# Routed window attention with MLP, then modulated deformable convolution

A Trainium2 kernel in raw Bass, and a series of changes to it. Each change is traced through the code, then its result is given.

The kernel works on 16 images, and each middle pass of `body` interleaves the attention and MLP stages of one image with the deformable convolution of the image before it, over 28 row-pair tiles of 9 slots each. SP issues the DMAs between DRAM and SBUF, PE does the matmuls into PSUM, ACT and DVE do the pointwise work, and Pool prepares the row weights and adds the residual. For tiles whose `flag` is set, Pool also runs `general`, which gathers samples by indirect DMA. Buffers such as `xb`, `pxy`, `ub` and `hats` are rings of two or four slots. Engines are ordered by semaphores whose awaited counts `cnt` computes from the image and the step, and dependent instructions on one engine are separated by `drain`.

## The inputs

The reference program's inputs, by name, type and shape:

~~~text
x: float32 [16, 128, 56, 56]
L0_conv_pos_w: float32 [128, 1, 3, 3]
L0_conv_pos_b: float32 [128]
L0_conv_ln1_g: float32 [128]
L0_conv_ln1_b: float32 [128]
L0_conv_qkv_w: float32 [128, 384]
L0_conv_qkv_b: float32 [384]
L0_conv_lepe_w: float32 [128, 1, 5, 5]
L0_conv_lepe_b: float32 [128]
L0_conv_wo_w: float32 [128, 128]
L0_conv_wo_b: float32 [128]
L0_conv_ln2_g: float32 [128]
L0_conv_ln2_b: float32 [128]
L0_conv_mlp_w1: float32 [128, 384]
L0_conv_mlp_b1: float32 [384]
L0_conv_mlp_w2: float32 [384, 128]
L0_conv_mlp_b2: float32 [128]
L1_conv_feat_s: float32 [2, 128, 64, 64]
L1_conv_w_atten: float32 [128, 128]
L1_conv_w_fsm: float32 [128, 128]
L1_conv_w_off: float32 [128, 256]
L1_conv_w_offmask: float32 [216, 128, 3, 3]
L1_conv_b_offmask: float32 [216]
L1_conv_w_dcn: float32 [128, 128, 3, 3]
L1_conv_b_dcn: float32 [128]
~~~

## The kernel

This version passes the check below. Parts that the changes do not touch are left out, as marked.

~~~python
from contextlib import ExitStack
import numpy as np
import concourse.bass as bass
from concourse import mybir
F32 = mybir.dt.float32
U32 = mybir.dt.uint32
ALU = mybir.AluOpType
ACT = mybir.ActivationFunctionType
AX = mybir.AxisListType
B, C, H, W = 16, 128, 56, 56
NIMG = B
PIX = H * W
HEADS, HD, NWIN, WS, TOPK = 4, 32, 7, 8, 4
P2, W2 = NWIN * NWIN, WS * WS
BAND = WS * W
NB = NWIN
HID = 3
SCALE = float(C) ** -0.5
SH, SW = 64, 64
G, KK, CG = 8, 9, 16
S = G * KK
XP = 64
NT = H // 2
TP = 2 * XP
WR = 6
SPLIT = False
CP = 4
CPG = 3
Q = CPG * 3
NS = 2 * CP
GP = CP * CPG
GS = 2 * GP
NG = 3
MID = (WR - 1) / 2.0
OFW = (H + 2) * XP + 2
PADX, PADR = W + 2, H + 2
FXR = H + 6
MROWS = PADX * G * PADR
MAGIC = 12582912.0
LOWEST = -80.0
ORDER = [(s // KK, s % KK) for s in range(S)]
NSL = NT * Q
OM, PXT, VT, WD, WYH = 0, 2, (3, 4, 6), 7, 2
PXS, BC = 5, (6, 6, 8)
# ... lines 45 to 47 left out
SWIN = 3
BSL = NWIN * SWIN
# ... lines 50 to 52 left out
NKV = 4
NOSB = 8
KV_USES = [len(range(s, P2, NKV)) for s in range(NKV)]
PIECE = (0, 0, 1, 1, 2, 2, 2)
PIECES = ((0, 2), (2, 4), (4, 7))
FXP = ((2, 16), (16, 31), (31, 45), (45, 60))
FXT = tuple(-(-max(a - 7, 0) // 2) for a, _ in FXP)
FXF = tuple((b - 1) // 2 + 1 for _, b in FXP)
CONSTS = {}
def const_layout():
    at = 0
    for name, n in (("ident", 128), ("fold", 64), ("mean", 128), ("centre", 128), ("posadd", 3 * S), ("kyrow", S),
                    ("gidx", S), ("ibase", B), ("rows", WR), ("xneg", 1), ("mid", 1), ("valid", 1), ("eps", 1),
                    ("wres", 4 * H), ("wbat", 2 * B)):
        CONSTS[name] = (at, n)
        at += n
    return at
NCONST = const_layout()
def resize_matrix(n_in, n_out):
    inv = np.float32(n_in / n_out)
    kscale = max(inv, np.float32(1.0))
    at = (np.arange(n_out, dtype=np.float32) + np.float32(0.5)) * inv - np.float32(0.5)
    x = np.abs(at[None, :] - np.arange(n_in, dtype=np.float32)[:, None]) / kscale
    w = np.maximum(np.float32(0), np.float32(1) - x)
    return (w / w.sum(0, keepdims=True)).astype(np.float32)
def constants():
    c = np.zeros((128, NCONST), np.float32)
    def put(name, v):
        a, n = CONSTS[name]
        c[:, a:a + n] = v
    p = np.arange(128)
    half, x = p // XP, p % XP
    k = np.array([k for _, k in ORDER])
    g = np.array([g for g, _ in ORDER])
    put("ident", np.eye(128))
    put("fold", np.concatenate([np.eye(64), np.eye(64)], 0))
    put("mean", 1.0 / C)
    put("centre", np.eye(128) - 1.0 / C)
    dy = np.broadcast_to((2 + half * (not SPLIT))[:, None], (128, S))
    put("posadd", np.concatenate([dy, x[:, None] + (k % 3 - 1)[None], np.zeros((128, S))], 1))
    put("kyrow", (k // 3 - 3)[None] + (half if SPLIT else 0 * half)[:, None])
    put("gidx", (PADR * G + g * PADR + 1)[None])
    put("ibase", (np.arange(B) * MROWS)[None])
    put("rows", np.arange(WR)[None])
    put("xneg", -x[:, None])
    put("mid", -MID)
    put("valid", (x < W)[:, None])
    put("eps", 1e-6)
    m = resize_matrix(SH, H)
    wres = np.zeros((4, H), np.float32)
    for y in range(H):
        for t in range(4):
# ... lines 105 to 111 left out
def build(nc, a, out):
    fmap = nc.dram_tensor("map_columns", (NIMG * MROWS, CG), F32, kind="Internal").ap()
    fm5 = fmap.rearrange("(i x g r) c -> i x g r c", x=PADX, g=G, r=PADR)
    fup = nc.dram_tensor("feat_up", (NIMG, C, PIX), F32, kind="Internal").ap()
    qd = nc.dram_tensor("q_windows", (P2, C, W2), F32, kind="Internal").ap()
    kd = nc.dram_tensor("k_windows", (P2, C, W2), F32, kind="Internal").ap()
    vd = nc.dram_tensor("v_windows", (P2, W2, C), F32, kind="Internal").ap()
    xdd = nc.dram_tensor("x_after_mlp", (NIMG, C, PIX), F32, kind="Internal").ap()
    pxd = nc.dram_tensor("sample_columns", (4, S, TP), F32, kind="Internal").ap()
    with ExitStack() as ctx:
        def sb(name, shape, dt=F32, c=ctx):
            return c.enter_context(nc.sbuf_tensor(name, shape, dt))
        def sem(name):
            return ctx.enter_context(nc.semaphore(name))
        hb = [ctx.enter_context(nc.psum_tensor(f"windows{n}", [128, 2, 512], F32)) for n in range(2)]
        bs, bv_, bm, bp = [ctx.enter_context(nc.psum_tensor(n, [128, 512], F32))
# ... lines 128 to 130 left out
        def const(name):
            at, n = CONSTS[name]
            return cst[:, at:at + n] if at < nmain else csu[:, at - nmain:at - nmain + n]
        tctx = ExitStack()
        csu = sb("csu", [128, NCONST - nmain], c=tctx)
# ... lines 136 to 158 left out
        def col(n):
            return cols[:, n:n + 1]
# ... lines 161 to 196 left out
        flag = sb("flag", [1, 4], U32)
        wy = [sb(f"wy{s}", [128, S, WR]) for s in range(2)]
        prod = sb("prod", [128, GS, WR, CG])
        val = [sb(f"val{s}", [128, S * CG]) for s in range(2)]
        valt = sb("valt", [128, KK, TP])
# ... lines 202 to 295 left out
        block = ctx.enter_context(nc.Block())
        def hold(eng, name):
            eng.sem_inc(s_hold[name], 1)
        def image(i):
            return i if isinstance(i, int) else i[0] if i[1] == 0 else i[0] + i[1]
        def after(i, n):
            return i + n if isinstance(i, int) else (i[0], i[1] + n)
        def cnt(i, each, n):
            return i * each + n if isinstance(i, int) else i[0] * each + (i[1] * each + n)
        def wait(eng, s, n):
            if not (isinstance(n, int) and n <= 0):
                eng.wait_ge(s, n)
        def band(t, b):
            return t[:, b * BAND:(b + 1) * BAND]
        def rows_of(b):
            return lambda t: t.rearrange("p (r w c) -> p r w c", r=WS, c=WS)
        def win(t):
            return t.rearrange("p (w r c) -> p r w c", w=NWIN, c=WS)
        def tile_of(di, xi, t):
            return (di, t) if t < NT else (xi, t - NT)
        def upto(i, t):
            n = cnt(i, NT, t)
            return min(n, NIMG * NT) if isinstance(n, int) else n
        def qkv_step(n):
            m = n - Q0
            if 0 <= m < NB * QS and m % QS in STEP:
                return m // QS, STEP.index(m % QS)
            return None, None
        def post_step(n):
            m = n - P0
            if 0 <= m < NB * BSL and m % BSL <= 9:
                return m // BSL, m % BSL
            return None, None
        def offset_step(n):
            m = n - O0
            if 0 <= m < 2 * NB:
                return m // 2, m % 2
            return None, None
# ... lines 334 to 342 left out
        def conv_rows(t):
            return lambda k: (2 * t + k // 3) * XP + k % 3
        @block.sync
        def _(sp):
# ... lines 347 to 354 left out
            def map_store(i, s, n):
                sp.wait_ge(s_up, n + 1)
                sp.dma_start(fup[bass.ds(i, 1)].rearrange("a p n -> p (a n)"), fdense[s][:]).then_inc(s_fup[s], 16)
                for e in range(2):
                    sp.wait_ge(s_tev[e], n * 7 + 7)
                sp.dma_start(fm5[bass.ds(i, 1), 1:1 + W].rearrange("i x g r c -> (i x) (g r c)"),
                             fst[s][:].rearrange("p g r c -> p (g r c)")).then_inc(s_tst[s], 16)
# ... lines 362 to 375 left out
            for dst, src in loads:
                sp.dma_start(dst, src).then_inc(s_w, 16)
            def load_x(i):
                sp.dma_start(xpad[:, 2:2 + H, 2:2 + W], a["x"][bass.ds(image(i), 1)].rearrange(
                    "a p (h w) -> p (a h) w", w=W)).then_inc(s_xin, 16)
            def qkv_stores(i, b):
                w0 = b * NWIN
                sp.wait_ge(s_q, cnt(i, NB, b + 1))
                sp.dma_start(qd[w0:w0 + NWIN].rearrange("w p n -> p w n"),
                             qb[b % 2][:].rearrange("p (w n) -> p w n", w=NWIN)).then_inc(s_qst[b % 2], 16)
                sp.wait_ge(s_k, cnt(i, NB, b + 1))
                sp.dma_start(kd[w0:w0 + NWIN].rearrange("w p n -> p w n"),
                             kb[b % 2][:].rearrange("p (w n) -> p w n", w=NWIN)).then_inc(s_kst[b % 2], 16)
                sp.wait_ge(s_v, cnt(i, NB, b + 1))
                sp.dma_start(vd[w0:w0 + NWIN].rearrange("w n c -> n w c"), vb[:]).then_inc(s_vst, 16)
            def select(i):
                sp.wait_ge(s_ix, cnt(i, 1, 1))
                sp.dma_start(sel[:], ix8[0:P2, 0:TOPK]).then_inc(s_sel, 16)
                for s in range(2):
                    n = (NB + 1 - s) // 2
                    sp.wait_ge(s_qst[s], cnt(i, 16 * n, 16 * n))
                    hold(sp, "sp")
                    sp.wait_ge(s_kst[s], cnt(i, 16 * n, 16 * n))
                    hold(sp, "sp")
                sp.wait_ge(s_vst, cnt(i, 16 * NB, 16 * NB))
            def queries(i, b, part):
                j0, j1 = ((0, 4), (4, NWIN))[part]
                if b:
                    sp.wait_ge(s_sc, cnt(i, P2, (b - 1) * NWIN + j1))
                for h in range(HEADS):
                    sp.dma_start(qbd[h * HD:(h + 1) * HD, j0:j1, h, :],
                                 qd[b * NWIN + j0:b * NWIN + j1, h * HD:(h + 1) * HD].rearrange("w p n -> p w n")
                                 ).then_inc(s_qbd[part], 16)
            def keys_values(i, w):
                s = w % NKV
                if w >= NKV:
                    sp.wait_ge(s_pv, cnt(i, P2, w - NKV + 1))
                hold(sp, "sp")
                for m in range(TOPK):
                    v = sp.value_load(sel[0:1, w * TOPK + m:w * TOPK + m + 1], min_val=0, max_val=P2 - 1)
                    sp.dma_start(ksel[s][:, m * W2:(m + 1) * W2],
                                 kd[bass.ds(v, 1)].rearrange("a p n -> p (a n)")).then_inc(s_kv[s], 16)
                    sp.dma_start(vsel[s][(m % 2) * 64:(m % 2) * 64 + 64, m // 2, :],
                                 vd[bass.ds(v, 1)].rearrange("a n c -> n (a c)")).then_inc(s_kv[s], 16)
            def feat_up_band(i, b):
                sp.wait_ge(s_xm, cnt(i, NB, NB))
                if b >= 2:
                    sp.wait_ge(s_p6, cnt(i, NB, b - 1))
                hold(sp, "sp")
                sp.dma_start(ub[b % 2], fup[bass.ds(image(i), 1), :, b * BAND:(b + 1) * BAND].rearrange(
                    "a p n -> p (a n)")).then_inc(s_ub[b % 2], 16)
            def x_slot(i, n):
                if n == 0 and i == 0:
                    load_x(0)
                b, k = qkv_step(n - QS)
                if k == 0:
                    qkv_stores(i, b)
                if n == R0 + 1:
                    select(i)
                    for part in range(2):
                        queries(i, 0, part)
                    sp.wait_ge(s_sel, cnt(i, 16, 16))
                for w in range(P2):
                    if n == max(A0 + SWIN * (w - 2), R0 + 1):
                        keys_values(i, w)
                for b in range(1, NB):
                    for part, j in enumerate((3, 6)):
                        if n == A0 + SWIN * ((b - 1) * NWIN + j) + 1:
                            queries(i, b, part)
                b, k = post_step(n)
                if k == 9:
                    sp.wait_ge(s_xm, cnt(i, NB, b + 1))
                    hold(sp, "sp")
                    sp.dma_start(xdd[bass.ds(image(i), 1), :, b * BAND:(b + 1) * BAND].rearrange("a p n -> p (a n)"),
                                 band(xw, b)).then_inc(s_xst, 16)
                if n == P0 + 6 * BSL + 2:
                    sp.wait_ge(s_ol, cnt(i, NB, NB))
                    hold(sp, "sp")
                    load_x(after(i, 1))
                for b in range(NB):
                    if n == (O0 - 2 if b < 2 else O0 + 2 * (b - 2) + 2):
                        feat_up_band(i, b)
            def map_piece(i, p, done):
                wait(sp, s_win, done)
                hold(sp, "sp")
                r0, r1 = FXP[p]
                for h in range(2):
                    sp.dma_start(fx[XP * h:XP * h + W, :, r0:r1, :].rearrange("p g r c -> p g (r c)"),
                                 fm5[bass.ds(image(i), 1), 1:1 + W, :, r0 - 2:r1 - 2, :].rearrange(
                                     "a x g r c -> (a x) g (r c)")).then_inc(s_fx[p], 16)
            def load_tile(i, t):
                sp.wait_ge(s_xst, cnt(i, 16 * NB, 16 * NB))
                hold(sp, "sp")
                wait(sp, s_ost[t % 4], cnt(i, 16 * NT // 4, 16 * (t // 4)))
                hold(sp, "sp")
                sp.dma_start(xb[t % 4][:].rearrange("p h w -> p (h w)"),
                             xdd[bass.ds(image(i), 1), :, 2 * t * W:2 * (t + 1) * W].rearrange("a p n -> p (a n)")
                             ).then_inc(s_xl[t % 4], 16)
            def store_tile(i, t):
                sp.wait_ge(s_fin, cnt(i, NT, t + 1))
                hold(sp, "sp")
                sp.dma_start(out[bass.ds(image(i), 1), :, 2 * t:2 * t + 2, :].rearrange("a p h w -> p (a h w)"),
                             xb[t % 4][:].rearrange("p h w -> p (h w)")).then_inc(s_ost[t % 4], 16)
            def store_columns(i, t):
                sp.wait_ge(s_pxc, cnt(i, NT, t + 1))
                sp.dma_start(pxd[t % 4], pxs[t % 2][:]).then_inc(s_pst[t % 2], 16)
            def spread_columns(i, t, g):
                sp.wait_ge(s_pst[t % 2], cnt(i, 16 * NT // 2, 16 * (t // 2 + 1)))
                hold(sp, "sp")
                wait(sp, s_win, cnt(i, 2 * Q * NT, 2 * (Q * (t - 2) + CPG * (g + 1))))
                v = pxd[t % 4].rearrange("(k a j) n -> a k j n", a=2, j=CP)
                for h in range(2):
                    sp.dma_start(hats[XP * h:XP * h + W, t % 2, g].rearrange("p (k j) n -> p k (j n)", j=CP),
                                 v[h, CPG * g:CPG * (g + 1)].rearrange("k j n -> k (j n)").partition_broadcast(W)
                                 ).then_inc(s_hb[(t % 2) * NG + g], 16)
            def body(xi, di):
                for t in range(NT):
                    for q in range(Q):
                        n = t * Q + q
                        if di is not None:
                            if q == 0:
# ... lines 497 to 499 left out
                            if q == 1:
                                if t >= 2:
                                    store_tile(di, t - 2)
                                elif not (isinstance(di, int) and di == 0):
                                    store_tile(after(di, -1), t - 2 + NT)
                        if xi is not None:
                            if q == 0 and t in FXF[0:3]:
                                p = FXF.index(t)
                                map_piece(xi, p, 0 if di is None else cnt(di, 2 * Q * NT, 2 * Q * t))
                            x_slot(xi, n)
                        fi, ft = tile_of(di, xi, t + 2)
# ... lines 511 to 520 left out
                body((i, 0), (i, -1))
            body(None, NIMG - 1)
            for t in range(NT - 2, NT):
                store_tile(NIMG - 1, t)
            for s in range(4):
                sp.wait_ge(s_ost[s], 16 * NIMG * NT // 4)
            sp.wait_ge(s_xin, 16 * (NIMG + 1))
        @block.gpsimd
        def _(pool):
            def bound_masks(i, t):
                m = pxy[t % 4][:, 2 * S:3 * S]
                pool.wait_ge(s_pxy, cnt(i, NT, t + 1))
                hold(pool, "pool")
                pool.tensor_scalar(m, m, LOWEST, None, ALU.max).then_inc(s_cl, 1)
            def row_distances(i, t):
                wait(pool, s_wm, cnt(i, NT * Q, Q * (t - 1)))
                pool.wait_ge(s_pxy, cnt(i, NT, t + 1))
                pool.tensor_tensor(wy[t % 2][:], pxy[t % 4][:, 0:S].unsqueeze(2).to_broadcast([128, S, WR]),
                                   const("rows").unsqueeze(1).to_broadcast([128, S, WR]), ALU.subtract).then_inc(s_wa, 1)
            def row_weights(i, t):
                pool.wait_ge(s_msk, cnt(i, NT, t + 1))
                pool.wait_ge(s_wh, cnt(i, NT, t + 1))
                pool.tensor_tensor(wy[t % 2][:], wy[t % 2][:],
                                   pxy[t % 4][:, 2 * S:3 * S].unsqueeze(2).to_broadcast([128, S, WR]),
                                   ALU.mult).then_inc(s_wy, 1)
            def finish(i, t):
                pool.wait_ge(s_rt, cnt(i, NT, t + 1))
                pool.wait_ge(s_xl[t % 4], cnt(i, 16 * NT // 4, 16 * (t // 4 + 1)))
                x = xb[t % 4][:]
                pool.tensor_tensor(x, x, rt[t % 2][:].rearrange("p (h w) -> p h w", w=XP)[:, :, 0:W],
                                   ALU.add).then_inc(s_fin, 1)
            def general(i, t):
                pool.wait_ge(s_val, cnt(i, NG * NT, NG * (t + 1)))
                pool.wait_ge(s_fl, cnt(i, NT, t + 1))
                hold(pool, "pool")
                f = pool.value_load(flag[0:1, t % 4:t % 4 + 1], min_val=0, max_val=1)
                with pool.If(f > 0):
# ... lines 558 to 568 left out
                    pool.tensor_scalar(gfl[:], gfl[:], -MAGIC, None, ALU.add)
                    pool.drain()
                    gtf = gw[:].rearrange("p s x y -> p (s x y)")[:, 0:2 * S]
                    pool.tensor_tensor(gtf, gfl[:], gpos[:], ALU.subtract)
                    pool.drain()
                    pool.tensor_scalar(gtf, gtf, 0.0, None, ALU.is_gt)
                    pool.drain()
                    pool.tensor_tensor(gfl[:], gfl[:], gtf, ALU.subtract)
                    pool.drain()
                    pool.tensor_scalar(gfl[:], gfl[:], float(H - 1), None, ALU.min)
                    pool.drain()
                    pool.tensor_tensor(gpos[:], gpos[:], gfl[:], ALU.subtract)
                    pool.drain()
                    pool.tensor_scalar(gfl[:, S:], gfl[:, S:], float(G * PADR), None, ALU.mult)
                    pool.drain()
                    pool.tensor_tensor(gfl[:, 0:S], gfl[:, 0:S], gfl[:, S:], ALU.add)
                    pool.drain()
                    pool.tensor_tensor(gfl[:, 0:S], gfl[:, 0:S], const("gidx"), ALU.add)
                    pool.drain()
                    for x in range(2):
                        for y in range(2):
                            pool.tensor_scalar(gix[:, :, x, y], gfl[:, 0:S], gib[:, 0:1], float(x * G * PADR + y),
                                               ALU.add, ALU.add)
                    m = p[:, 2 * S:3 * S]
                    pool.tensor_tensor(gw[:, :, 1, 1], gpos[:, 0:S], m, ALU.mult)
                    pool.drain()
                    pool.tensor_tensor(gw[:, :, 1, 0], m, gw[:, :, 1, 1], ALU.subtract)
                    pool.drain()
                    lx = gpos[:, S:].unsqueeze(2).to_broadcast([128, S, 2])
                    pool.tensor_tensor(gw[:, :, 0], gw[:, :, 1], lx, ALU.mult)
                    pool.drain()
                    pool.tensor_tensor(gw[:, :, 0], gw[:, :, 1], gw[:, :, 0], ALU.subtract)
                    pool.drain()
                    pool.tensor_tensor(gw[:, :, 1], gw[:, :, 1], lx, ALU.mult)
                    pool.drain()
                    for n in range(S // 8):
                        for s in range(8):
                            for x in range(2):
                                for y in range(2):
                                    pool.indirect_dma_start(
                                        gbuf[:, s, x, y], None, fmap,
                                        bass.IndirectOffsetOnAxis(ap=gix[:, 8 * n + s, x, y:y + 1], axis=0)
                                    ).then_inc(s_fb, 16)
                        pool.wait_ge(s_fb, 32 * 16)
                        hold(pool, "pool")
                        pool.inc_swdge_sem([s_fb], [32 * 16], mode="sub")
                        g = gbuf[:].rearrange("p s x y c -> p (s x y) c")
# ... lines 616 to 624 left out
            def body(xi, di):
                for t in range(NT):
                    if di is not None:
                        if t:
                            general(di, t - 1)
                        elif not (isinstance(di, int) and di == 0):
                            general(after(di, -1), NT - 1)
                    ni, nt = tile_of(di, xi, t + 1)
# ... lines 633 to 639 left out
                    if di is not None:
                        if t:
                            finish(di, t - 1)
                        elif not (isinstance(di, int) and di == 0):
                            finish(after(di, -1), NT - 1)
            pool.wait_ge(s_mz, 1)
# ... lines 646 to 653 left out
        def _(pe):
# ... lines 655 to 669 left out
            for m in range(3):
                pe.matmul(bm[:, m:m + 1], wqkv[:, m * C:(m + 1) * C], col(B1), start=True, stop=True)
            for m in range(HID):
                mm = pe.matmul(bm[:, 3 + m:4 + m], w1[:, m * C:(m + 1) * C], col(B2), start=True, stop=True)
            mm.then_inc(s_fold, 1)
            def qkv_bank(i, b, m):
# ... lines 676 to 683 left out
                elif m in (2, 3):
                    pe.wait_ge(s_xe, cnt(i, 3 * NB, 3 * b + m - 1))
                else:
                    pe.wait_ge((s_q, s_k, s_vc)[m - 4], cnt(i, NB, b + 1))
                return (bp, bs)[(7 * b + m) % 2]
            def qkv_matmul(i, b, k):
                if k == 0:
# ... lines 691 to 693 left out
                    pe.wait_ge(s_pos, cnt(i, 3, PIECE[b] + 1))
                    pe.matmul(bank[:, 0:BAND], const("centre"), band(xw, b), start=True, stop=True).then_inc(s_u, 2)
                elif k == 1:
                    bank = qkv_bank(i, b, 1)
                    pe.wait_ge(s_xe, cnt(i, 3 * NB, 3 * b + 1))
                    pe.matmul(bank[:, 0:BAND], const("mean"), t2[:], start=True, stop=True).then_inc(s_u, 2)
                elif k == 2:
                    for m in range(2):
                        bank = qkv_bank(i, b, 2 + m)
                        pe.wait_ge(s_y, cnt(i, NB, b + 1))
                        pe.matmul(bank[:, 0:BAND], wqkv[:, m * C:(m + 1) * C], yw[:],
                                  start=True, stop=True).then_inc(s_u, 2)
                else:
                    bank = qkv_bank(i, b, 4)
                    pe.matmul(bank[:, 0:BAND], wqkv[:, 2 * C:], yw[:], start=True, stop=True).then_inc(s_u, 2)
                    bank = qkv_bank(i, b, 5)
                    for j in range(4):
                        mm = pe.matmul(bank[0:64, j * C:(j + 1) * C], yw[:, j * W2:(j + 1) * W2], wqkv[:, 2 * C:],
                                       start=True, stop=True)
                    mm.then_inc(s_u, 2)
            def qkv_matmul_last(i, b):
                bank = qkv_bank(i, b, 6)
                for j in range(4, NWIN):
                    mm = pe.matmul(bank[0:64, (j - 4) * C:(j - 3) * C], yw[:, j * W2:(j + 1) * W2], wqkv[:, 2 * C:],
                                   start=True, stop=True)
                mm.then_inc(s_u, 2)
            def route(i):
                pe.wait_ge(s_v, cnt(i, NB, NB))
                pe.wait_ge(s_qm, cnt(i, NB, NB))
                pe.matmul(bp[0:P2, 0:P2], qm[:], km[:], start=True, stop=True).then_inc(s_lg, 1)
            def scores(i, w):
                s, b, j = w % NKV, w // NWIN, w % NWIN
# ... lines 726 to 736 left out
            def turn(i, w):
                pe.wait_ge(s_ex, cnt(i, P2, w + 1))
                for h in range(2):
                    for m in range(2):
                        mm = pe.transpose(bs[:, (2 * h + m) * 128:(2 * h + m + 1) * 128],
                                          pr[:, h, m * 128:(m + 1) * 128], ident)
                mm.then_inc(s_tr, 1)
            def pv(i, w):
                pe.wait_ge(s_pt, cnt(i, P2, w + 1))
                for h in range(2):
                    for m in range(2):
                        mm = pe.matmul(bs[:, h * W2:(h + 1) * W2], pt[:, h, m, :],
                                       vsel[w % NKV][:, m, h * W2:(h + 1) * W2], start=(m == 0), stop=(m == 1))
                mm.then_inc(s_pv, 1)
            def post(i, b, k):
# ... lines 752 to 761 left out
                elif k == 1:
                    pe.wait_ge(s_ol, cnt(i, NB, b + 1))
                    pe.matmul(bp[:, 0:BAND], wo[:], ol[:], start=True, stop=True).then_inc(s_po, 1)
                elif k == 2:
                    pe.wait_ge(s_xa, cnt(i, NB, b + 1))
                    pe.matmul(bp[:, 0:BAND], const("centre"), band(xw, b), start=True, stop=True).then_inc(s_po, 1)
                elif k == 3:
                    pe.wait_ge(s_c2, cnt(i, NB, b + 1))
                    pe.matmul(bp[:, 0:BAND], const("mean"), t2[:], start=True, stop=True).then_inc(s_po, 1)
                elif k in (4, 5, 6):
                    m = k - 4
                    if m == 0:
                        pe.wait_ge(s_z2, cnt(i, NB, b + 1))
                    else:
                        pe.wait_ge(s_hc, cnt(i, 2 * HID * NB, 2 * (HID * b + m)))
                    pe.matmul(bp[:, 0:BAND], w1[:, m * C:(m + 1) * C], yw[:], start=True, stop=True).then_inc(s_po, 1)
                elif k == 8:
                    pe.wait_ge(s_gl, cnt(i, NB, b + 1))
# ... lines 780 to 782 left out
            def gate(i):
                pe.wait_ge(s_pl, cnt(i, 1, 1))
                pe.matmul(bp[:, 0:1], watt[:], pool1[:, 0:1], start=True, stop=True).then_inc(s_gm, 1)
            def offset_features(i, b, k):
                if k == 0:
                    pe.wait_ge(s_gw, cnt(i, 1, 1))
                    if b:
                        pe.wait_ge(s_of, cnt(i, NB, b))
                    pe.matmul(bp[:, 0:BAND], wfg[:], band(xw, b), start=True, stop=True).then_inc(s_p5, 1)
                else:
                    per = 16 * ((NB + 1 - b % 2) // 2)
                    pe.wait_ge(s_ub[b % 2], cnt(i, per, 16 * (b // 2 + 1)))
                    pe.wait_ge(s_fa, cnt(i, NB, b + 1))
                    pe.matmul(bp[:, 0:BAND], woff[:, 0, :], t1[:], start=True, stop=False)
                    pe.matmul(bp[:, 0:BAND], woff[:, 1, :], ub[b % 2], start=False, stop=True).then_inc(s_p6, 1)
            def offsets(i, t):
                pe.wait_ge(s_of, cnt(i, NB, min((2 * t + 2) // WS, NB - 1) + 1))
# ... lines 800 to 805 left out
            def turn_columns(i, t):
# ... lines 807 to 811 left out
                pe.wait_ge(s_vm, cnt(i, NT, t + 1))
                pe.matmul(bm[0:1, 472:473], vmx[:], const("valid"), start=True, stop=True).then_inc(s_fm, 1)
            def windows(i, t, q):
                if q == 0:
# ... lines 816 to 845 left out
            def deform(i, t):
                pe.wait_ge(s_ve, cnt(i, NG * NT, NG * t + NG))
                wait(pe, s_rt, cnt(i, NT, t))
                pe.wait_ge(s_fl, upto(i, t + 4))
                for k in range(KK):
                    mm = pe.matmul(bm[:, 216:344], wdcn[:, k, :], valt[:, k, :], start=(k == 0), stop=(k == KK - 1))
                mm.then_inc(s_do, 1)
            def x_first(i, n):
                m = n - A0
                if 0 <= m < SWIN * P2 and m % SWIN == 0:
                    scores(i, m // SWIN)
                if 0 <= m < SWIN * P2 and m % SWIN == 2:
                    pv(i, m // SWIN)
# ... lines 859 to 910 left out
            def map_copy(n, r):
                act.wait_ge(s_tmm, n * 14 + r + 1)
                act.activation(fst[n % 2][:, :, 1 + 4 * r:5 + 4 * r, :].rearrange("p g r c -> p r g c"),
                               bs[0:W].rearrange("p (r g c) -> p r g c", r=4, g=G), ACT.Copy).then_inc(s_tev[0], 1)
# ... lines 915 to 972 left out
            def v_last(i, b):
                bank = (bp, bs)[(7 * b + 6) % 2]
                act.wait_ge(s_u, cnt(i, 2 * 49, 2 * (7 * b + 7)))
                act.activation(vb[:, 4:NWIN, :], bank[0:64, 0:3 * C].rearrange("p (w c) -> p w c", c=C),
                               ACT.Copy).then_inc(s_v, 1)
            def exps(i, w):
                act.wait_ge(s_mx, cnt(i, P2, w + 1))
                for h in range(2):
                    ex = act.activation(pr[:, h, :], bs[:, h * 256:(h + 1) * 256], ACT.Exp,
                                        bias=nmx[w % 2][:, h:h + 1], accum_out=sm[w % 2][:, h:h + 1])
                ex.then_inc(s_ex, 1)
            def copy_turned(i, w):
                act.wait_ge(s_tr, cnt(i, P2, w + 1))
                act.activation(pt[:].rearrange("p h m q -> p (h m q)"), bs[:], ACT.Copy).then_inc(s_pt, 1)
# ... lines 987 to 1004 left out
            def gate(i):
                act.wait_ge(s_gm, cnt(i, 1, 1))
                act.activation(pool1[:, 1:2], bp[:, 0:1], ACT.Relu)
                act.drain()
                act.activation(pool1[:, 2:3], pool1[:, 1:2], ACT.Exp, scale=-1.0).then_inc(s_ge, 1)
# ... lines 1010 to 1020 left out
            def column_hats(i, t, q):
                g = q // CPG
                act.wait_ge(s_hb[(t % 2) * NG + g], cnt(i, 32 * NT // 2, 32 * (t // 2 + 1)))
                v = hats[:, t % 2, g, (q % CPG) * CP:(q % CPG + 1) * CP, :].rearrange("p j n -> p (j n)")
                act.activation(v, v, ACT.Abs, bias=const("xneg"))
                act.drain()
                act.activation(v, v, ACT.Relu, scale=-1.0, bias=1.0).then_inc(s_hat, 1)
            def copy_columns(i, t):
                wait(act, s_pst[t % 2], cnt(i, 16 * NT // 2, 16 * (t // 2)))
                act.wait_ge(s_px, cnt(i, NT, t + 1))
                act.activation(pxs[t % 2][:], bv_[0:S, 384:512], ACT.Copy).then_inc(s_pxc, 1)
            def outside(i, t):
                act.wait_ge(s_pxy, cnt(i, NT, t + 1))
                wait(act, s_fm, cnt(i, NT, t))
                act.activation(tmpf[:], pxy[t % 4][:, 0:S], ACT.Abs, bias=const("mid"))
                act.drain()
                act.activation(tmpf[:], tmpf[:], ACT.Relu, bias=const("mid"), accum_out=vmx[:]).then_inc(s_vm, 1)
# ... lines 1038 to 1045 left out
            def row_hats(i, t):
                v = wy[t % 2][:].rearrange("p s r -> p (s r)")
                act.wait_ge(s_wa, cnt(i, NT, t + 1))
                act.activation(v, v, ACT.Abs)
                act.drain()
                act.activation(v, v, ACT.Relu, scale=-1.0, bias=1.0).then_inc(s_wh, 1)
            def copy_samples(i, t, g):
                wait(act, s_do, cnt(i, NT, t))
                act.wait_ge(s_vt, cnt(i, NG * NT, NG * t + g + 1))
                act.activation(valt[:, 3 * g:3 * g + 3, :].rearrange("p k q -> p (k q)"), bv_[:, 0:384],
                               ACT.Copy).then_inc(s_ve, 1)
            def relu(i, t):
                act.wait_ge(s_do, cnt(i, NT, t + 1))
                wait(act, s_fin, cnt(i, NT, t - 1))
                act.activation(rt[t % 2][:], bm[:, 216:344], ACT.Relu, bias=col(BD)).then_inc(s_rt, 1)
            def x_slot(i, n):
                m = n - A0
                if 0 <= m < SWIN * P2 and m % SWIN == 0:
                    exps(i, m // SWIN)
                b, k = qkv_step(n)
                if k is not None:
                    qkv(i, b, k)
                if n == Q0 + NB * QS:
                    v_last(i, NB - 1)
                b, k = post_step(n)
                if k is not None:
                    post(i, b, k)
                if n == G0 + 1:
                    gate(i)
                b, k = offset_step(n)
                if k is not None:
                    offset_features(i, b, k)
                if 0 <= m < SWIN * P2 and m % SWIN == 1:
                    copy_turned(i, m // SWIN)
# ... lines 1080 to 1112 left out
        def _(dve):
# ... lines 1114 to 1158 left out
            def map_copies(n):
                if n >= 2:
                    dve.wait_ge(s_tst[n % 2], 16 * (n // 2))
                for r in range(1, NT // 2, 2):
                    dve.wait_ge(s_tmm, n * 14 + r + 1)
                    dve.tensor_copy(fst[n % 2][:, :, 1 + 4 * r:5 + 4 * r, :].rearrange("p g r c -> p r g c"),
                                    bp[0:W].rearrange("p (r g c) -> p r g c", r=4, g=G)).then_inc(s_tev[1], 1)
# ... lines 1166 to 1187 left out
            def pos_taps(i, n):
# ... lines 1189 to 1191 left out
                for k in (4, 0, 1, 2, 3, 5, 6, 7, 8)[3 * j:3 * j + 3]:
                    y, x = k // 3, k % 3
                    v = xpad[:, 1 + y + b0 * WS:1 + y + b1 * WS, 1 + x:1 + x + W]
                    if k == 4:
# ... lines 1196 to 1198 left out
                        last = dve.tensor_scalar(o, v, posw[:, 4:5], col(POSB), ALU.mult, ALU.add)
                    else:
                        dve.drain()
                        last = dve.scalar_tensor_tensor(out=o, in0=v, scalar=posw[:, k:k + 1], in1=o,
# ... lines 1203 to 1225 left out
            def maxes(i, w):
                dve.wait_ge(s_sc, cnt(i, P2, w + 1))
                dve.tensor_reduce(nmx[w % 2][:], bs[:].rearrange("p (h k) -> p h k", h=2),
                                  AX.X, ALU.max, negate=True).then_inc(s_mx, 1)
            def scale_heads(i, w):
                if w >= NOSB:
# ... lines 1232 to 1241 left out
            def lepe(i, b, k):
# ... lines 1243 to 1245 left out
                if k == 0:
                    if b == 0:
                        dve.wait_ge(s_vc, cnt(i, NB, NB))
                    else:
                        dve.wait_ge(s_po, cnt(i, 8 * NB, 8 * (b - 1) + 2))
                    dve.tensor_scalar(olv, v, lepw[:, 0:1], col(LB), ALU.mult, ALU.add)
                else:
                    dve.drain()
                    dve.scalar_tensor_tensor(out=olv, in0=v, scalar=lepw[:, k:k + 1], in1=olv,
                                             op0=ALU.mult, op1=ALU.add)
            def post(i, b, k):
                if k == 0:
                    dve.drain()
                    dve.wait_ge(s_po, cnt(i, 8 * NB, 8 * b + 1))
                    olr = rows_of(b)(ol[:])
                    dve.tensor_tensor(olr, olr, win(bp[:, 0:BAND]), ALU.add).then_inc(s_ol, 1)
                elif k == 1:
                    dve.wait_ge(s_po, cnt(i, 8 * NB, 8 * b + 2))
# ... lines 1264 to 1272 left out
            def pooled(i):
                dve.drain()
                dve.tensor_reduce(pool1[:, 3:4], xw[:], AX.X, ALU.add)
                dve.drain()
                dve.tensor_scalar(pool1[:, 0:1], pool1[:, 3:4], 1.0 / PIX, None, ALU.mult).then_inc(s_pl, 1)
# ... lines 1278 to 1282 left out
                dve.drain()
                dve.tensor_scalar(pool1[:, 3:4], pool1[:, 3:4], 1.0, None, ALU.add)
                dve.drain()
                dve.tensor_scalar(wfg[:], wfsm[:], pool1[:, 3:4], None, ALU.mult).then_inc(s_gw, 1)
            def offsets(i, t):
                dve.wait_ge(s_om, cnt(i, NT, t + 1))
                wait(dve, s_vok, cnt(i, NT, t - 3))
                dve.tensor_tensor(pxy[t % 4][:], bm[:, 0:3 * S], padd[:], ALU.add).then_inc(s_pxy, 1)
            def flags(i, t):
                dve.wait_ge(s_fm, cnt(i, NT, t + 1))
                dve.tensor_scalar(flag[0:1, t % 4:t % 4 + 1], bm[0:1, 472:473], 0.0, None, ALU.is_gt).then_inc(s_fl, 1)
            def weigh(i, t, q):
                if q % CPG == 0:
                    dve.drain()
                if q == 0:
                    dve.wait_ge(s_wy, cnt(i, NT, t + 1))
                dve.wait_ge(s_win, cnt(i, 2 * Q * NT, 2 * (t * Q + q + 1)))
                x = hb[(t * Q + q) % 2][:, :, 0:CP * WR * CG].rearrange("p a (m c) -> p a m c", c=CG)
                w = wy[t % 2][:, q * NS:(q + 1) * NS, :].rearrange("p (a j) r -> p a (j r)", a=2)
                o = prod[:, (q % CPG) * NS:(q % CPG + 1) * NS].rearrange("p (a j) r c -> p a (j r) c", a=2)
                dve.tensor_tensor(o, x, w.unsqueeze(3).to_broadcast([128, 2, CP * WR, CG]), ALU.mult).then_inc(s_wm, 1)
            def add_rows(i, t, g):
                n = WR // 2
                dve.drain()
                dve.tensor_tensor(prod[:, :, 0:n], prod[:, :, 0:n], prod[:, :, n:2 * n], ALU.add)
                dve.drain()
                dve.tensor_tensor(prod[:, :, 0], prod[:, :, 0], prod[:, :, 1], ALU.add)
                dve.drain()
                wait(dve, s_vt, cnt(i, NG * NT, NG * (t - 2) + g + 1))
                dve.tensor_tensor(val[t % 2][:, g * GS * CG:(g + 1) * GS * CG].rearrange("p (s c) -> p s c", c=CG),
                                  prod[:, :, 0], prod[:, :, 2 if n == 3 else 4], ALU.add).then_inc(s_val, 1)
            def x_slot(i, n):
                if n < 9:
                    pos_taps(i, n)
                b, k = qkv_step(n)
                if k is not None:
                    qkv(i, b, k)
                if n == R0:
                    route(i)
                b, k = post_step(n)
                if k is not None:
                    post(i, b, k)
                if n == G0:
                    pooled(i)
                if n == G0 + 2:
                    gate(i)
                b, taps = lepe_taps(n)
                for k in taps:
                    lepe(i, b, k)
# ... lines 1332 to 1356 left out
def kernel(**inputs):
    import concourse.bacc as bacc
    from concourse.bass_utils import run_bass_kernel_spmd
    v = {k: np.asarray(x) for k, x in inputs.items()}
    om = v["L1_conv_w_offmask"].reshape(3 * S, C, KK)
    order = np.array([(g * KK + k) * 2 + d for d in range(2) for g, k in ORDER] + [2 * S + g * KK + k for g, k in ORDER])
    qkv_b = v["L0_conv_qkv_b"]
    m1 = v["L0_conv_mlp_b1"]
    dcn = v["L1_conv_w_dcn"].reshape(C, C, KK).transpose(1, 2, 0)
    x = v["x"].reshape(B, C, PIX)
    arrays = {
        "x": np.concatenate([x, x[:1]]),
        "feat_s": v["L1_conv_feat_s"].reshape(2, C, SH * SW),
        "consts": constants(),
# ... lines 1371 to 1373 left out
        "w_om_t": om[order].transpose(1, 2, 0),
        "w_dcn_t": np.stack([dcn[g * CG:(g + 1) * CG, k] for g, k in ORDER]).reshape(KK, 128, C).transpose(1, 0, 2),
        "pos_w": v["L0_conv_pos_w"].reshape(C, 9), "lepe_w": v["L0_conv_lepe_w"].reshape(C, 25),
        "cols": np.stack([v["L0_conv_pos_b"], v["L0_conv_ln1_g"], v["L0_conv_ln1_b"], qkv_b[0:C], qkv_b[C:2 * C],
                          qkv_b[2 * C:], v["L0_conv_lepe_b"], v["L0_conv_wo_b"], v["L0_conv_ln2_g"],
                          v["L0_conv_ln2_b"], v["L0_conv_mlp_b2"], v["L1_conv_b_dcn"],
                          m1[0:C], m1[C:2 * C], m1[2 * C:]], axis=1),
        "b_om": v["L1_conv_b_offmask"][order],
    }
    arrays = {k: np.ascontiguousarray(x) for k, x in arrays.items()}
    nc = bacc.Bacc("TRN2", target_bir_lowering=False, num_devices=1)
    aps = {k: nc.dram_tensor("in_" + k, x.shape, mybir.dt.from_np(x.dtype), kind="ExternalInput").ap()
           for k, x in arrays.items()}
    out = nc.dram_tensor("out", (B, C, H, W), F32, kind="ExternalOutput").ap()
# ... lines 1388 to 1391 left out
~~~

## The check

Each version is built for the chip and then run in the instruction-level simulator with its race detector on. The run must end, and the outputs must be finite and agree with the reference within bounds. A version can fail by a data race (a PSUM bank conflict among them), a semaphore race, a deadlock, NaN or inf, wrong values, a read of memory that it has not written, or a refusal by the build. The simulator fills memory that was never written with NaN and refuses most reads of bytes that still belong to an earlier tile.

## Change 1, to the kernel above

~~~diff
--- before.py
+++ after.py
@@ -421,12 +421,13 @@
                 sp.wait_ge(s_xm, cnt(i, NB, NB))
                 if b >= 2:
                     sp.wait_ge(s_p6, cnt(i, NB, b - 1))
-                hold(sp, "sp")
                 sp.dma_start(ub[b % 2], fup[bass.ds(image(i), 1), :, b * BAND:(b + 1) * BAND].rearrange(
                     "a p n -> p (a n)")).then_inc(s_ub[b % 2], 16)
             def x_slot(i, n):
-                if n == 0 and i == 0:
-                    load_x(0)
+                if n == 0:
+                    wait(sp, s_ol, cnt(i, NB, 0))
+                    if isinstance(i, int) and i == 0:
+                        load_x(0)
                 b, k = qkv_step(n - QS)
                 if k == 0:
                     qkv_stores(i, b)
@@ -445,7 +446,6 @@
                 b, k = post_step(n)
                 if k == 9:
                     sp.wait_ge(s_xm, cnt(i, NB, b + 1))
-                    hold(sp, "sp")
                     sp.dma_start(xdd[bass.ds(image(i), 1), :, b * BAND:(b + 1) * BAND].rearrange("a p n -> p (a n)"),
                                  band(xw, b)).then_inc(s_xst, 16)
                 if n == P0 + 6 * BSL + 2:
@@ -481,7 +481,6 @@
                 sp.dma_start(pxd[t % 4], pxs[t % 2][:]).then_inc(s_pst[t % 2], 16)
             def spread_columns(i, t, g):
                 sp.wait_ge(s_pst[t % 2], cnt(i, 16 * NT // 2, 16 * (t // 2 + 1)))
-                hold(sp, "sp")
                 wait(sp, s_win, cnt(i, 2 * Q * NT, 2 * (Q * (t - 2) + CPG * (g + 1))))
                 v = pxd[t % 4].rearrange("(k a j) n -> a k j n", a=2, j=CP)
                 for h in range(2):
~~~

The change drops the `hold` calls in `feat_up_band`, the `xdd` store and `spread_columns`, and makes `x_slot` wait on `s_ol` at `n == 0`. Two things are to be checked: whether the remaining waits alone keep those three DMAs behind the last users of `ub`, `xw` and `hats`, and whether the `s_ol` count awaited at `n == 0` is reached without anything SP issues later.

`hold` is `eng.sem_inc(s_hold[name], 1)`, which adds to a semaphore and waits for nothing. `feat_up_band` keeps its `s_xm` wait for 7i + 7 and, from band 2, its `s_p6` wait for 7i + b - 1. PE raises `s_p6` with the matmul that reads `ub[b % 2]`, so for band 4 the count covers band 2, the slot's last reader. The `xdd` store keeps its wait for 7i + b + 1 on `s_xm`. `spread_columns` keeps `s_pst` and `s_win`, the latter up to the last slot of tile t - 2, group g. The Trainium skill, under "DMA: Bandwidth & Descriptors", has the issuing sequencer wait before dispatch, so each DMA stays behind its waits.

At `n == 0`, image 0 asks for a count of 0, which `wait` skips, and `load_x(0)` still runs. Image i asks for 7i on `s_ol`, which DVE's `post` raises once per band. SP already waited for that same count during image i - 1, before `load_x(after(i, 1))`. The new wait is therefore already met when SP arrives, and nothing SP issues later is needed.

Verdict: it passes the check.

Result: the version passed the check.

## Change 2, to the kernel above

~~~diff
--- before.py
+++ after.py
@@ -88,7 +88,7 @@
     put("fold", np.concatenate([np.eye(64), np.eye(64)], 0))
     put("mean", 1.0 / C)
     put("centre", np.eye(128) - 1.0 / C)
-    dy = np.broadcast_to((2 + half * (not SPLIT))[:, None], (128, S))
+    dy = np.broadcast_to((2 + (0 if SPLIT else half))[:, None], (128, S))
     put("posadd", np.concatenate([dy, x[:, None] + (k % 3 - 1)[None], np.zeros((128, S))], 1))
     put("kyrow", (k // 3 - 3)[None] + (half if SPLIT else 0 * half)[:, None])
     put("gidx", (PADR * G + g * PADR + 1)[None])
@@ -394,9 +394,7 @@
                 for s in range(2):
                     n = (NB + 1 - s) // 2
                     sp.wait_ge(s_qst[s], cnt(i, 16 * n, 16 * n))
-                    hold(sp, "sp")
                     sp.wait_ge(s_kst[s], cnt(i, 16 * n, 16 * n))
-                    hold(sp, "sp")
                 sp.wait_ge(s_vst, cnt(i, 16 * NB, 16 * NB))
             def queries(i, b, part):
                 j0, j1 = ((0, 4), (4, NWIN))[part]
@@ -465,7 +463,6 @@
                                      "a x g r c -> (a x) g (r c)")).then_inc(s_fx[p], 16)
             def load_tile(i, t):
                 sp.wait_ge(s_xst, cnt(i, 16 * NB, 16 * NB))
-                hold(sp, "sp")
                 wait(sp, s_ost[t % 4], cnt(i, 16 * NT // 4, 16 * (t // 4)))
                 hold(sp, "sp")
                 sp.dma_start(xb[t % 4][:].rearrange("p h w -> p (h w)"),
@@ -481,7 +478,6 @@
                 sp.dma_start(pxd[t % 4], pxs[t % 2][:]).then_inc(s_pst[t % 2], 16)
             def spread_columns(i, t, g):
                 sp.wait_ge(s_pst[t % 2], cnt(i, 16 * NT // 2, 16 * (t // 2 + 1)))
-                hold(sp, "sp")
                 wait(sp, s_win, cnt(i, 2 * Q * NT, 2 * (Q * (t - 2) + CPG * (g + 1))))
                 v = pxd[t % 4].rearrange("(k a j) n -> a k j n", a=2, j=CP)
                 for h in range(2):
@@ -578,7 +574,6 @@
                     pool.tensor_scalar(gfl[:], gfl[:], float(H - 1), None, ALU.min)
                     pool.drain()
                     pool.tensor_tensor(gpos[:], gpos[:], gfl[:], ALU.subtract)
-                    pool.drain()
                     pool.tensor_scalar(gfl[:, S:], gfl[:, S:], float(G * PADR), None, ALU.mult)
                     pool.drain()
                     pool.tensor_tensor(gfl[:, 0:S], gfl[:, 0:S], gfl[:, S:], ALU.add)
@@ -598,7 +593,6 @@
                     pool.tensor_tensor(gw[:, :, 0], gw[:, :, 1], lx, ALU.mult)
                     pool.drain()
                     pool.tensor_tensor(gw[:, :, 0], gw[:, :, 1], gw[:, :, 0], ALU.subtract)
-                    pool.drain()
                     pool.tensor_tensor(gw[:, :, 1], gw[:, :, 1], lx, ALU.mult)
                     pool.drain()
                     for n in range(S // 8):
~~~

The change rewrites `dy`, drops `hold` calls in `select`, `load_tile` and `spread_columns`, and removes two `pool.drain()` calls in `general`. Two things are to be checked: whether the reads of `gfl` and `gw[:, :, 1]` by each subtract precede the in-place multiplies that now follow directly, and whether consecutive waits without `hold` still order the DMAs into `sel`, `xb` and `hats`.

In `general` the subtract into `gpos[:]` reads all 144 columns of `gfl`, and the multiply on `gfl[:, S:]` now follows directly, writing columns 72 to 143. The last `pool.drain()` stands before the subtract, and no wait lies between the two. The multiply writes column 72 first, while the subtract reads it 73rd. The later `gw` pair differs: both instructions walk the same `gw[:, :, 1]`, 72 by 2 elements.

`hold` only adds 1 to a semaphore. In `select` the calls that went stand after the DMA into `sel`, which still follows the `s_ix` wait, and `load_tile` and `spread_columns` keep both their waits, which SP passes in turn before issuing. `dy` is still `2 + half`, because `SPLIT` is False.

The write of `gfl[:, S:]` thus meets the subtract's read with nothing that closes it, a data race. On a chip each Q7 core finishes its 16 partitions of the subtract before starting the multiply, so only the simulator's rule is broken.

Verdict: it fails with a data race.

Result: the version failed with a data race.

~~~text
RaceCondition: Single-core race (core 0)
WRITE(gfl) without proper synchronization with prior op READ(gfl) which is Pool instruction #1616, but this WRITE is only synchronized with Pool instructions through #1615.
Prior Instruction I-46803 :  PL TensorTensor out=[dt.float32@gpos_set:[[144, 128], [1, 144]]] in=[dt.float32@gpos_set:[[144, 128], [1, 144]], dt.float32@gfl_set:[[144, 128], [1, 144]]] op=AluOpType.subtract 
Current Instruction I-46804 :  PL TensorScalarPtr out=[dt.float32@gfl_set+72:[[144, 128], [1, 72]]] in=[dt.float32@gfl_set+72:[[144, 128], [1, 72]], 464] op0=AluOpType.mult reverse0=False op1=AluOpType.bypass reverse1=False apply_transpose=False is_tensor_scalar_addr=False is_scalar_tensor_tensor=False is_tensor_tensor_scan=False negate_second_output=False 
~~~

## Change 3, to the kernel above

This one passes the check and is taken as given; a later change starts from it.

~~~diff
--- before.py
+++ after.py
@@ -22,8 +22,8 @@
 XP = 64
 NT = H // 2
 TP = 2 * XP
-WR = 6
-SPLIT = False
+WR = 5
+SPLIT = True
 CP = 4
 CPG = 3
 Q = CPG * 3
@@ -598,7 +598,6 @@
                     pool.tensor_tensor(gw[:, :, 0], gw[:, :, 1], lx, ALU.mult)
                     pool.drain()
                     pool.tensor_tensor(gw[:, :, 0], gw[:, :, 1], gw[:, :, 0], ALU.subtract)
-                    pool.drain()
                     pool.tensor_tensor(gw[:, :, 1], gw[:, :, 1], lx, ALU.mult)
                     pool.drain()
                     for n in range(S // 8):
@@ -1292,10 +1291,10 @@
                 dve.wait_ge(s_fm, cnt(i, NT, t + 1))
                 dve.tensor_scalar(flag[0:1, t % 4:t % 4 + 1], bm[0:1, 472:473], 0.0, None, ALU.is_gt).then_inc(s_fl, 1)
             def weigh(i, t, q):
+                if q == 0:
+                    dve.wait_ge(s_wy, cnt(i, NT, t + 1))
                 if q % CPG == 0:
                     dve.drain()
-                if q == 0:
-                    dve.wait_ge(s_wy, cnt(i, NT, t + 1))
                 dve.wait_ge(s_win, cnt(i, 2 * Q * NT, 2 * (t * Q + q + 1)))
                 x = hb[(t * Q + q) % 2][:, :, 0:CP * WR * CG].rearrange("p a (m c) -> p a m c", c=CG)
                 w = wy[t % 2][:, q * NS:(q + 1) * NS, :].rearrange("p (a j) r -> p a (j r)", a=2)
~~~

## Change 4, to the kernel above

~~~diff
--- before.py
+++ after.py
@@ -88,7 +88,7 @@
     put("fold", np.concatenate([np.eye(64), np.eye(64)], 0))
     put("mean", 1.0 / C)
     put("centre", np.eye(128) - 1.0 / C)
-    dy = np.broadcast_to((2 + half * (not SPLIT))[:, None], (128, S))
+    dy = np.broadcast_to((2 + (0 if SPLIT else half))[:, None], (128, S))
     put("posadd", np.concatenate([dy, x[:, None] + (k % 3 - 1)[None], np.zeros((128, S))], 1))
     put("kyrow", (k // 3 - 3)[None] + (half if SPLIT else 0 * half)[:, None])
     put("gidx", (PADR * G + g * PADR + 1)[None])
@@ -450,14 +450,12 @@
                                  band(xw, b)).then_inc(s_xst, 16)
                 if n == P0 + 6 * BSL + 2:
                     sp.wait_ge(s_ol, cnt(i, NB, NB))
-                    hold(sp, "sp")
                     load_x(after(i, 1))
                 for b in range(NB):
                     if n == (O0 - 2 if b < 2 else O0 + 2 * (b - 2) + 2):
                         feat_up_band(i, b)
             def map_piece(i, p, done):
                 wait(sp, s_win, done)
-                hold(sp, "sp")
                 r0, r1 = FXP[p]
                 for h in range(2):
                     sp.dma_start(fx[XP * h:XP * h + W, :, r0:r1, :].rearrange("p g r c -> p g (r c)"),
@@ -465,15 +463,12 @@
                                      "a x g r c -> (a x) g (r c)")).then_inc(s_fx[p], 16)
             def load_tile(i, t):
                 sp.wait_ge(s_xst, cnt(i, 16 * NB, 16 * NB))
-                hold(sp, "sp")
                 wait(sp, s_ost[t % 4], cnt(i, 16 * NT // 4, 16 * (t // 4)))
-                hold(sp, "sp")
                 sp.dma_start(xb[t % 4][:].rearrange("p h w -> p (h w)"),
                              xdd[bass.ds(image(i), 1), :, 2 * t * W:2 * (t + 1) * W].rearrange("a p n -> p (a n)")
                              ).then_inc(s_xl[t % 4], 16)
             def store_tile(i, t):
                 sp.wait_ge(s_fin, cnt(i, NT, t + 1))
-                hold(sp, "sp")
                 sp.dma_start(out[bass.ds(image(i), 1), :, 2 * t:2 * t + 2, :].rearrange("a p h w -> p (a h w)"),
                              xb[t % 4][:].rearrange("p h w -> p (h w)")).then_inc(s_ost[t % 4], 16)
             def store_columns(i, t):
~~~

The change rewrites `dy` and removes the `hold` calls before the DMAs of `load_x`, `map_piece`, `load_tile` and `store_tile`. Two things are to be checked: whether the load into `xb[t % 4]` still starts only after both the `s_xst` and `s_ost` waits are met, and whether `map_piece` overwrites rows of `fx` only after the window matmuls counted by `s_win` have read them.

`load_tile` first waits on `s_xst` for 112i + 112, which is seven `xdd` stores of 16 for this image. It then waits on `s_ost[t % 4]` for 112i + 16(t // 4), which counts every earlier `store_tile` from that slot. For t = 5 that includes the store of tile 1, the previous holder of slot 1. Both waits stand in SP's program ahead of `sp.dma_start`; the removed `hold` calls only did a `sem_inc`. The load therefore starts after both counts. `store_tile` likewise keeps its `s_fin` wait for 28i + t + 1, raised by `finish`.

For pieces 0 to 2 `map_piece` runs at the tiles `FXF[0:3]`, which are 8, 16 and 23, and keeps `wait(sp, s_win, done)`. At tile 8, `done` is 504 per earlier image plus 18·8 = 144. `weigh` awaits 2(tQ + q + 1), which is also 144 at tile 7, slot 8, so tiles 0 to 7 are finished. Piece 0 holds rows 2 to 15, and `FXF` puts their last use in tile 15 // 2 = 7.

`load_x` keeps its `s_ol` wait, and `dy` is unchanged because `half * (not SPLIT)` equals `half`.

Verdict: it passes the check.

Result: the version passed the check.

## Change 5, to the kernel above

~~~diff
--- before.py
+++ after.py
@@ -578,7 +578,6 @@
                     pool.tensor_scalar(gfl[:], gfl[:], float(H - 1), None, ALU.min)
                     pool.drain()
                     pool.tensor_tensor(gpos[:], gpos[:], gfl[:], ALU.subtract)
-                    pool.drain()
                     pool.tensor_scalar(gfl[:, S:], gfl[:, S:], float(G * PADR), None, ALU.mult)
                     pool.drain()
                     pool.tensor_tensor(gfl[:, 0:S], gfl[:, 0:S], gfl[:, S:], ALU.add)
~~~

The change removes the `pool.drain()` between the subtract that forms `gpos` and the in-place multiply of `gfl[:, S:]` in `general`. Two things are to be checked: whether the subtract reads `gfl[:, S:]` before the multiply overwrites it, and whether a later drain completes the write of `gpos` before the multiply into `gw[:, :, 1, 1]` reads it.

Inside `with pool.If(f > 0):`, `pool.tensor_tensor(gpos[:], gpos[:], gfl[:], ALU.subtract)` reads `gfl` over all 2·72 = 144 columns. The next Pool instruction is now the multiply whose input and output are both `gfl[:, S:]`, columns 72 to 143. The nearest earlier `pool.drain()` follows the `ALU.min`, so it closes nothing that the subtract does, and no semaphore is awaited between the two. The patterns do not line up either: the multiply's first element is column 72, which the subtract reaches as its 73rd. No drain or wait orders the write after the read.

The write of `gpos` is covered. A drain follows the multiply, another follows the add into `gfl[:, 0:S]` and a third follows the add of `const("gidx")`, all ahead of the read for `gw[:, :, 1, 1]`.

The overwrite of `gfl` is therefore a data race to the detector. The Trainium skill's "GPSIMD Engine Reference" has each Q7 core finish its own 16 partitions of one instruction before starting the next, so a chip would not be harmed here.

Verdict: it fails with a data race.

Result: the version failed with a data race.

~~~text
RaceCondition: Single-core race (core 0)
WRITE(gfl) without proper synchronization with prior op READ(gfl) which is Pool instruction #1616, but this WRITE is only synchronized with Pool instructions through #1615.
Prior Instruction I-47185 :  PL TensorTensor out=[dt.float32@gpos_set:[[144, 128], [1, 144]]] in=[dt.float32@gpos_set:[[144, 128], [1, 144]], dt.float32@gfl_set:[[144, 128], [1, 144]]] op=AluOpType.subtract 
Current Instruction I-47186 :  PL TensorScalarPtr out=[dt.float32@gfl_set+72:[[144, 128], [1, 72]]] in=[dt.float32@gfl_set+72:[[144, 128], [1, 72]], 464] op0=AluOpType.mult reverse0=False op1=AluOpType.bypass reverse1=False apply_transpose=False is_tensor_scalar_addr=False is_scalar_tensor_tensor=False is_tensor_tensor_scan=False negate_second_output=False 
~~~

## Change 6, on top of change 3

~~~diff
--- before.py
+++ after.py
@@ -445,7 +445,6 @@
                 b, k = post_step(n)
                 if k == 9:
                     sp.wait_ge(s_xm, cnt(i, NB, b + 1))
-                    hold(sp, "sp")
                     sp.dma_start(xdd[bass.ds(image(i), 1), :, b * BAND:(b + 1) * BAND].rearrange("a p n -> p (a n)"),
                                  band(xw, b)).then_inc(s_xst, 16)
                 if n == P0 + 6 * BSL + 2:
@@ -530,7 +529,6 @@
             def bound_masks(i, t):
                 m = pxy[t % 4][:, 2 * S:3 * S]
                 pool.wait_ge(s_pxy, cnt(i, NT, t + 1))
-                hold(pool, "pool")
                 pool.tensor_scalar(m, m, LOWEST, None, ALU.max).then_inc(s_cl, 1)
             def row_distances(i, t):
                 wait(pool, s_wm, cnt(i, NT * Q, Q * (t - 1)))
@@ -578,7 +576,6 @@
                     pool.tensor_scalar(gfl[:], gfl[:], float(H - 1), None, ALU.min)
                     pool.drain()
                     pool.tensor_tensor(gpos[:], gpos[:], gfl[:], ALU.subtract)
-                    pool.drain()
                     pool.tensor_scalar(gfl[:, S:], gfl[:, S:], float(G * PADR), None, ALU.mult)
                     pool.drain()
                     pool.tensor_tensor(gfl[:, 0:S], gfl[:, 0:S], gfl[:, S:], ALU.add)
@@ -598,6 +595,7 @@
                     pool.tensor_tensor(gw[:, :, 0], gw[:, :, 1], lx, ALU.mult)
                     pool.drain()
                     pool.tensor_tensor(gw[:, :, 0], gw[:, :, 1], gw[:, :, 0], ALU.subtract)
+                    pool.drain()
                     pool.tensor_tensor(gw[:, :, 1], gw[:, :, 1], lx, ALU.mult)
                     pool.drain()
                     for n in range(S // 8):
@@ -1291,10 +1289,10 @@
                 dve.wait_ge(s_fm, cnt(i, NT, t + 1))
                 dve.tensor_scalar(flag[0:1, t % 4:t % 4 + 1], bm[0:1, 472:473], 0.0, None, ALU.is_gt).then_inc(s_fl, 1)
             def weigh(i, t, q):
+                if q % CPG == 0:
+                    dve.drain()
                 if q == 0:
                     dve.wait_ge(s_wy, cnt(i, NT, t + 1))
-                if q % CPG == 0:
-                    dve.drain()
                 dve.wait_ge(s_win, cnt(i, 2 * Q * NT, 2 * (t * Q + q + 1)))
                 x = hb[(t * Q + q) % 2][:, :, 0:CP * WR * CG].rearrange("p a (m c) -> p a m c", c=CG)
                 w = wy[t % 2][:, q * NS:(q + 1) * NS, :].rearrange("p (a j) r -> p a (j r)", a=2)
~~~

The change removes `hold` from the `xdd` store and `bound_masks`, moves a drain's removal in `general` from the `gw` products to the `gpos` subtract, and restores the order in `weigh`. Two things are to be checked: whether the subtract reads `gfl[:, S:]` before the multiply overwrites it, and whether `bound_masks` touches `pxy[t % 4]` only after the `s_pxy` wait is met.

The subtract into `gpos[:]` in `general` takes `gfl[:]` as its second input, 144 columns. The multiply by `float(G * PADR)` now comes straight after it and writes `gfl[:, S:]`, the upper 72 of those columns. The last `pool.drain()` lies before the subtract, and the pair has no semaphore wait between its members. The multiply starts at column 72, while the subtract starts at column 0 and reads column 72 as its 73rd element.

`bound_masks` keeps `pool.wait_ge(s_pxy, cnt(i, NT, t + 1))`. DVE's `offsets` raises `s_pxy` on the instruction that writes `pxy[t % 4]`, once per tile, so the count 28i + t + 1 includes that write. The lost `hold` was an increment only, and the `xdd` store likewise keeps its `s_xm` wait.

The race is the write of `gfl` against the subtract's read. On a chip each Q7 core finishes its partitions' share of the subtract before starting the multiply, so only the simulator's rule is broken.

Verdict: it fails with a data race.

Result: the version failed with a data race.

~~~text
RaceCondition: Single-core race (core 0)
WRITE(gfl) without proper synchronization with prior op READ(gfl) which is Pool instruction #1616, but this WRITE is only synchronized with Pool instructions through #1615.
Prior Instruction I-47127 :  PL TensorTensor out=[dt.float32@gpos_set:[[144, 128], [1, 144]]] in=[dt.float32@gpos_set:[[144, 128], [1, 144]], dt.float32@gfl_set:[[144, 128], [1, 144]]] op=AluOpType.subtract 
Current Instruction I-47128 :  PL TensorScalarPtr out=[dt.float32@gfl_set+72:[[144, 128], [1, 72]]] in=[dt.float32@gfl_set+72:[[144, 128], [1, 72]], 464] op0=AluOpType.mult reverse0=False op1=AluOpType.bypass reverse1=False apply_transpose=False is_tensor_scalar_addr=False is_scalar_tensor_tensor=False is_tensor_tensor_scan=False negate_second_output=False 
~~~
